# A change to a kernel

A Trainium2 kernel in Tile for eight cores. Each change is traced through the code before it is run; then its result is given, and at the end why.

## The reference

~~~python
import numpy as np
import jax
import jax.numpy as jnp
def _softmax(x, axis=-1):
    return jax.nn.softmax(x, axis=axis)
def _gelu(x):
    return jax.nn.gelu(x, approximate=True)
def _silu(x):
    return jax.nn.silu(x)
def _sigmoid(x):
    return jax.nn.sigmoid(x)
def _layernorm(x, axis=-1, eps=1e-5):
    m = jnp.mean(x, axis=axis, keepdims=True)
    v = jnp.var(x, axis=axis, keepdims=True)
    return (x - m) / jnp.sqrt(v + eps)
def _scatter_add(tgt, idx, src, axis=0):
    return tgt.at[idx].add(src)
def _segment_sum(src, seg, n):
    return jax.ops.segment_sum(src, seg, n)
kernel_name = 'mk_rec_standalone_d1_rec_724ae1'
def setup_float32(seed: int = 0):
    np.random.seed(seed)
    _w = jnp.asarray
    def _rec_inputs():
        import jax
        import jax.numpy as jnp
        _rk = jax.random.key(0)
        r_feature_emb = 7.22013e-05 + 1.00017 * jax.random.normal(jax.random.fold_in(_rk, 1), (4096, 32, 64), jnp.float32)
        return r_feature_emb
    r_feature_emb = _rec_inputs()
    def _L0_rec_setup():
        import jax, jax.numpy as jnp
        import numpy as np
        from itertools import combinations
        NUM_FIELDS = 32
        EMBED = 64
        PAIRS = np.array(list(combinations(range(NUM_FIELDS), 2)), dtype=np.int32)
        key = jax.random.key(0)
        k1, k2 = jax.random.split(key)
        feature_emb = jax.random.normal(k1, (4096, NUM_FIELDS, EMBED), dtype=jnp.float32)
        W = jax.random.normal(k2, (PAIRS.shape[0], EMBED, EMBED), dtype=jnp.float32) * (1.0 / np.sqrt(EMBED))
        return {'feature_emb': feature_emb, 'W': W}
    _L0_rec_all = _L0_rec_setup()
    _L0_rec_in = {k: v for k, v in _L0_rec_all.items() if k in ('W', )}
    del _L0_rec_all
    return {
        "r_feature_emb": r_feature_emb,
        "L0_rec_W": _L0_rec_in["W"],
    }
def reference_float32(r_feature_emb, L0_rec_W):
    import jax
    import jax.numpy as jnp
    def _L0_rec_ref(feature_emb, W):
        import jax, jax.numpy as jnp
        import numpy as np
        from itertools import combinations
        NUM_FIELDS = 32
        EMBED = 64
        PAIRS = np.array(list(combinations(range(NUM_FIELDS), 2)), dtype=np.int32)
        idx_i = jnp.asarray(PAIRS[:, 0])
        idx_j = jnp.asarray(PAIRS[:, 1])
        v_i = feature_emb[:, idx_i, :]
        v_j = feature_emb[:, idx_j, :]
        proj = jnp.einsum('bpe,pfe->bpf', v_i, W)
        return proj * v_j
    y = _L0_rec_ref(r_feature_emb, L0_rec_W)
    return y
_drawn_inputs = setup_float32
def setup_float32(seed=0):
    import zlib
    import numpy as np
    out = dict(_drawn_inputs(seed))
    spreads = {}
    factors = {}
    for name, (base, spread) in spreads.items():
        noise = np.random.default_rng([zlib.crc32(name.encode()), seed]).standard_normal(out[name].shape)
        drawn = base * np.exp(spread * noise) if base else spread * noise
        out[name] = jnp.asarray(drawn.astype(out[name].dtype))
    for name, factor in factors.items():
        out[name] = (out[name] * factor).astype(out[name].dtype)
    return out
def setup_inputs():
    return {k: jnp.asarray(v).astype(jnp.bfloat16) for k, v in setup_float32(0).items()}
def reference(**inputs):
    out = reference_float32(**{k: v.astype(jnp.float32) for k, v in inputs.items()})
    return jax.tree.map(lambda v: v.astype(jnp.bfloat16), out)
~~~

## The kernel

This version passes the check below.

~~~python
from contextlib import ExitStack
from concourse import bass, mybir
from concourse.libnrt import PhysicalAddress, get_dma_mask_from_physical, logical_to_physical_core_id
from concourse.masks import make_identity
NF = 32
E = 64
NP = 496
CP = 32
SUB = 8
HEAD = 2 * SUB
NEAR = HEAD + 1
NT = 4
NB = 3
LAG = 2
GROUPS = [list(range(8))]
OPENING = [(1, 2), (4, 5, 6), (3, 7)]
STEADY = [(1, 2, 5, 6), (3, 7, 4)]
LENDER = 4
FAR_LENDERS = (4, 5)
BORROWERS = (0, 1)
SIBLING = 1
FAR_ROUND = 2
BF = mybir.dt.bfloat16
F32 = mybir.dt.float32
ENG = mybir.EngineType
OFF = [i * (NF - 1) - i * (i - 1) // 2 for i in range(NF)]
def input_shard_spec():
    return {}
def segments(p0, p1):
    out = []
    for i in range(NF - 1):
        lo, hi = max(p0, OFF[i]), min(p1, OFF[i] + NF - 1 - i)
        if lo < hi:
            out.append((i, lo, hi, i + 1 + lo - OFF[i]))
    return out
def chip_cores(arm):
    me = arm.logical % 8
    return me, [logical_to_physical_core_id(arm.logical - me + r, arm.node_id_4) for r in range(8)]
def kernel(tc, ins, outs):
    nc = tc.nc
    x = ins["r_feature_emb"].rearrange("(h t b) f e -> h t b (f e)", t=NT, b=128)
    w = ins["L0_rec_W"].rearrange("p f e -> (p f) e")
    out = outs[0].rearrange("(k t b) p f -> k t b (p f)", b=128, t=NT)
    chunks = [(0, HEAD)] + [(p, p + CP) for p in range(HEAD, NP, CP)]
    rounds = [(c, t) for c in range(len(chunks)) for t in range(NT)]
    with (
        tc.sbuf_pool(name="const", bufs=1) as const,
        tc.sbuf_pool(name="wt", bufs=2) as wt_pool,
        tc.sbuf_pool(name="xt", bufs=4) as xt_pool,
        tc.sbuf_pool(name="stage", bufs=6) as st_pool,
        tc.sbuf_pool(name="slots", bufs=1) as sl_pool,
        tc.psum_pool(name="pt", bufs=2) as pt_pool,
        tc.psum_pool(name="pm", bufs=3) as pm_pool,
        tc.manual_schedule(engines={ENG.SP, ENG.PE, ENG.Activation, ENG.DVE, ENG.Pool}),
        ExitStack() as stack,
    ):
        slots = [[None] + [sl_pool.tile([128, CP * E], BF, name=f"slot{b}_{p}") for p in range(1, 8)] for b in range(NB)]
        wns = [const.tile([128, (b - a) // SUB, 4, E], BF, name=f"wn{a}") for a, b in chunks]
        far = const.tile([128, NT, (NF - NEAR) * E], BF, name="far")
        cc = stack.enter_context(
            tc.collective(
                replica_groups=GROUPS,
                shared_outs=[s[:] for sl in slots for s in sl[1:]] + [wn[:] for wn in wns[1:]] + [far[:]],
                sems=3 + NB + len(OPENING) + (NB - 1) * len(STEADY),
                alternate_barrier_sems=True,
            )
        )
        books, done, credit, pool = cc.sems[0], cc.sems[1:3], cc.sems[3 : 3 + NB], cc.sems[3 + NB :]
        landed = [[pool.pop() for _ in (STEADY if b else OPENING)] for b in range(NB)]
        def arrivals(rnd):
            return STEADY if rnd else OPENING
        warm = const.tile([128, 1], BF, name="warm")
        nc.vector.memset(warm[:], 0.0)
        nc.scalar.copy(warm[:], warm[:])
        ident = const.tile([128, 128], BF, name="ident")
        make_identity(nc, ident[:])
        xs = [const.tile([128, NEAR * E], BF, name=f"x{t}") for t in range(NT)]
        near = NEAR * E
        first = (SUB + 1) * E
        share = NT // len(FAR_LENDERS)
        loan_x = const.tile([128, share, (NF - NEAR) * E], BF, name="loan_x")
        def load_w(c, **kw):
            p0, p1 = chunks[c]
            src = w[p0 * E : p1 * E, :].rearrange("(u q s) e -> q u (s e)", q=128, s=4)
            nc.sync.dma_start(out=wns[c][:].rearrange("q u s e -> q u (s e)"), in_=src, **kw)
        def load_far(h):
            nc.sync.dma_start(out=far[:], in_=x[h][:, :, near:].rearrange("t b c -> b t c"))
        def load_x(h, t, a, b):
            nc.sync.dma_start(out=xs[t][:, a:b], in_=x[h, t][:, a:b])
        def field(t, i, n=1):
            src, lo = (xs[t][:], i) if i < NEAR else (far[:, t, :], i - NEAR)
            return src[:, lo * E : (lo + n) * E]
        load_w(0)
        for arm in tc.SwitchCoreId([ENG.SP], n=128):
            h = arm.logical % 8
            load_x(h, 0, 0, first)
            load_x(h, 0, first, near)
            for t in range(1, NT):
                load_x(h, t, 0, near)
            if h in FAR_LENDERS:
                u = share * FAR_LENDERS.index(h)
                nc.sync.dma_start(
                    out=loan_x[:], in_=x[SIBLING, u : u + share, :, near:].rearrange("t b c -> b t c")
                )
            elif h == 0:
                load_far(h)
        pid = nc.sync.partition_id()
        root = pid == 0
        reader = pid > BORROWERS[-1]
        load_w(1, cond=reader)
        def flip_w(c, wt, u, m, copies):
            ps = pt_pool.tile([E, 8, 128], BF, name="ps")
            for k in range(m):
                for s in range(4):
                    nc.tensor.transpose(ps[:, 4 * k + s, :], wns[c][:, u + k, s, :], ident[:])
            for k in range(m):
                copies[k](
                    wt[:, (u + k) * 512 : (u + k + 1) * 512].rearrange("e (q s) -> e q s", s=4),
                    ps[:, 4 * k : 4 * k + 4, :].rearrange("e s q -> e q s"),
                )
        def flip_x(c, t, copy):
            fields = [i for i, *_ in segments(*chunks[c])]
            ps = pt_pool.tile([E, 8, 128], BF, name="ps")
            xt = xt_pool.tile([E, 8, 128], BF, name="xt")
            for k, i in enumerate(fields):
                nc.tensor.transpose(ps[:, k, :], field(t, i), ident[:])
            copy(xt[:, : len(fields), :], ps[:, : len(fields), :])
            return xt, fields[0]
        def project(c, xt, i0, wt, pm, h, b):
            p0, p1 = chunks[c]
            for i, lo, hi, j in segments(b, b + SUB):
                nc.tensor.matmul(
                    pm[:, (lo - h) * E : (hi - h) * E],
                    xt[:, i - i0, :],
                    wt[:, (lo - p0) * E : (hi - p0) * E],
                    start=True,
                    stop=True,
                )
        def scale(c, t, st, pm, h, a, b):
            p0, p1 = chunks[c]
            for i, lo, hi, j in segments(a, b):
                cut = min(max(lo + NEAR - j, lo), hi)
                for u, v in ((lo, cut), (cut, hi)):
                    if u < v:
                        nc.vector.tensor_mul(
                            st[:, (u - p0) * E : (v - p0) * E],
                            pm[:, (u - h) * E : (v - h) * E],
                            field(t, j + u - lo, v - u),
                        )
        def store(k, c, t, src, a, b):
            p0, p1 = chunks[c]
            nc.sync.dma_start(
                out=out[k, t][:, a * E : b * E], in_=src[:, (a - p0) * E : (b - p0) * E], cond=root
            )
        stages = []
        def loan(rnd, q):
            c = rnd // NT + 1
            due = rnd % NT == 2 if q else rnd == 0 or rnd > NT and rnd % NT == 1
            return c if due and c < len(chunks) else None
        def lendings(rnd, me):
            sends = []
            for q in BORROWERS:
                c = loan(rnd, q)
                if c and me == LENDER:
                    sends.append((q, wns[c][:], wns[c][:]))
            if rnd == FAR_ROUND and me in FAR_LENDERS:
                u = share * FAR_LENDERS.index(me)
                sends.append((SIBLING, far[:, u : u + share, :], loan_x[:]))
            return sends
        def settle(rnd):
            for arm in tc.SwitchCoreId([ENG.Pool], n=128):
                me, phys = chip_cores(arm)
                if me:
                    used = [stages[rnd][:]]
                    n = get_dma_mask_from_physical(arm.pa.phys, phys[0]).bit_count()
                    for q, _, src in lendings(rnd, me):
                        used.append(src)
                        n += get_dma_mask_from_physical(arm.pa.phys, phys[q]).bit_count()
                    cc.wait_inc(done[rnd % 2], n, acquire_for_writing=used, block_collective=True)
                elif rnd >= NB:
                    cc.wait_inc(done[rnd % 2], 7, block_collective=True)
        def exchange(rnd):
            c, t = rounds[rnd]
            p0, p1 = chunks[c]
            cols = (p1 - p0) * E
            buf = rnd % NB
            sl = slots[buf]
            st = stages[rnd]
            lent = loan(rnd, 0)
            for arm in tc.SwitchCoreId([ENG.Pool], n=128):
                me, phys = chip_cores(arm)
                def path(r):
                    to = PhysicalAddress.from_phys(phys[r], node_id=arm.node_id_4)
                    return to, get_dma_mask_from_physical(arm.pa.phys, phys[r])
                to, mask = path(0 if me else 1)
                late = loan(rnd - 1, SIBLING) if rnd else None
                if me == SIBLING and late:
                    lenders = [p for p in range(8) for _ in lendings(rnd - 1, p)]
                    n = sum(get_dma_mask_from_physical(phys[p], phys[me]).bit_count() for p in lenders)
                    got = [wns[late][:]] + ([far[:]] if rnd - 1 == FAR_ROUND else [])
                    cc.wait_inc(books, n, acquire=got, block_collective=True)
                if me:
                    (group,) = [g for g, who in enumerate(arrivals(rnd)) if me in who]
                    if rnd >= NB:
                        cc.wait_inc(credit[buf], 1, block_collective=True)
                    cc.remote_dma(
                        sl[me][:, :cols],
                        st[:, :cols],
                        remote_sem=landed[buf][group],
                        local_sem=done[rnd % 2],
                        dma_engine_mask=mask,
                        pid=to.pnc,
                        routing_id=to.rid,
                    )
                    for q, dst, src in lendings(rnd, me):
                        to, mask = path(q)
                        cc.remote_dma(
                            dst,
                            src,
                            remote_sem=books if q else landed[buf][group],
                            local_sem=done[rnd % 2],
                            dma_engine_mask=mask,
                            pid=to.pnc,
                            routing_id=to.rid,
                        )
                else:
                    if rnd >= NB:
                        signals, free = [], 0xFFFF
                        for p in range(1, 8):
                            to, mask = path(p)
                            bit = mask & free & -(mask & free)
                            free &= ~bit
                            signals.append(
                                bass.RemoteDMATransfer(
                                    srcs=[],
                                    dsts=[bass.Dst(None, rid=to.rid, pnc=to.pnc, write_sem=credit[buf].sem)],
                                    dma_engine_mask=bit,
                                )
                            )
                        nc.gpsimd.clobber_nop([nc.gpsimd.lower_ap(s[:]) for s in sl[1:]])
                        cc.remote_dma_fused(signals, local_sem=done[rnd % 2])
                    elif rnd == 0:
                        cc.wait_entry_barrier(synchronizes=[])
                    for g, who in enumerate(arrivals(rnd)):
                        n = sum(
                            get_dma_mask_from_physical(phys[p], phys[0]).bit_count() * (2 if lent and p == LENDER else 1)
                            for p in who
                        )
                        got = [sl[p][:] for p in who] + ([wns[lent][:]] if lent and LENDER in who else [])
                        cc.wait_inc(landed[buf][g], n, acquire=got)
        def drain(rnd, who):
            c, t = rounds[rnd]
            for p in who:
                store(p, c, t, slots[rnd % NB][p], *chunks[c])
        near_peers, *others = OPENING
        order = {1: [(0, near_peers)], 3: [(1, who) for who in STEADY] + [(2, STEADY[0])], 4: [(2, STEADY[1])]}
        for k in range(3, len(rounds)):
            order.setdefault(min(k + LAG, len(rounds) - 1), []).extend((k, who) for who in arrivals(k))
        wt = None
        pieces = [0, 1, *range(len(rounds) - 6, len(rounds))]
        for rnd, (c, t) in enumerate(rounds):
            p0, p1 = chunks[c]
            n = (p1 - p0) // SUB
            if rnd == 0:
                wt = wt_pool.tile([E, CP * E], BF, name="wt")
                flip_w(c, wt, 0, 1, [nc.scalar.copy])
                flips = [flip_x(c, t, nc.vector.tensor_copy)]
                flip_w(c, wt, 1, 1, [nc.vector.tensor_copy])
            elif t == 0:
                wt = wt_pool.tile([E, CP * E], BF, name="wt")
                for u in range(0, n, 2):
                    flip_w(c, wt, u, 2, [nc.scalar.copy] * 2)
            if 0 < rnd < len(rounds) - 1:
                flips.append(flip_x(*rounds[rnd + 1], nc.scalar.copy))
            xt, i0 = flips[rnd]
            st = st_pool.tile([128, CP * E], BF, name="st")
            stages.append(st)
            step = 2 * SUB if c else SUB
            for h in range(p0, p1, step):
                pm = pm_pool.tile([128, 2 * SUB * E], F32, name="pm")
                for b in range(h, h + step, SUB):
                    project(c, xt, i0, wt, pm, h, b)
                if rnd == 0 and h == p0:
                    flips.append(flip_x(*rounds[1], nc.scalar.copy))
                scale(c, t, st, pm, h, h, h + step)
                if rnd in pieces:
                    store(0, c, t, st, h, h + step)
            if rnd not in pieces:
                store(0, c, t, st, p0, p1)
            if rnd >= 2:
                settle(rnd - 2)
            if rnd == NB:
                for who in others:
                    drain(0, who)
            exchange(rnd)
            if rnd == 2:
                for arm in tc.SwitchCoreId([ENG.SP], n=128):
                    h = arm.logical % 8
                    if h not in BORROWERS:
                        load_far(h)
            if 2 <= rnd - 1 < len(chunks):
                load_w(rnd - 1, cond=reader)
            for k, who in order.get(rnd, ()):
                drain(k, who)
        for k in range(len(rounds) - 2, len(rounds)):
            settle(k)
~~~

## The check

Each version is built for the chip and then run in the instruction-level simulator with its race detector on. The run must end, and the outputs must be finite and agree with the reference within bounds. A version can fail by a data race, a semaphore race, a deadlock, NaN or inf, wrong values, a read of memory that it has not written, or a refusal by the build. The simulator fills memory that was never written with NaN and refuses most reads of bytes that still belong to an earlier tile. Tile gives a tile its slot at its first write; tiles of one tag take their slots in the order in which the code first writes them, while other ready work may be reordered; a deadlock over slots is found when the kernel is built. The race detector takes semaphore waits and drains, with what follows from them, as order. Queue order serves between TensorE's matmuls and transposes, except in the row-tile case below; on another engine it does not order a compute instruction's write after an earlier compute instruction's read, whatever the distance. It also counts as data races, when nothing orders them, two engines on one PSUM bank and 32-partition quadrant, reads included; two matmuls from different row tiles of one tiling mode into one bank and quadrant; and two Pool instructions in which different Q7 cores both read or both write the same 16 partitions, the cores being counted from each operand's start partition. A wait on an engine's compute instruction covers its earlier compute instructions. Most reads of SBUF or PSUM bytes last written under another tensor's name are refused, padding included.

## Change 1, to the kernel above

~~~diff
--- before.py
+++ after.py
@@ -97,12 +97,7 @@
             load_x(h, 0, first, near)
             for t in range(1, NT):
                 load_x(h, t, 0, near)
-            if h in FAR_LENDERS:
-                u = share * FAR_LENDERS.index(h)
-                nc.sync.dma_start(
-                    out=loan_x[:], in_=x[SIBLING, u : u + share, :, near:].rearrange("t b c -> b t c")
-                )
-            elif h == 0:
+            if h == 0:
                 load_far(h)
         pid = nc.sync.partition_id()
         root = pid == 0
@@ -167,6 +162,17 @@
                 u = share * FAR_LENDERS.index(me)
                 sends.append((SIBLING, far[:, u : u + share, :], loan_x[:]))
             return sends
+        def receive(rnd):
+            late = loan(rnd, SIBLING)
+            if not late:
+                return
+            for arm in tc.SwitchCoreId([ENG.Pool], n=128):
+                me, phys = chip_cores(arm)
+                if me == SIBLING:
+                    lenders = [p for p in range(8) for _ in lendings(rnd, p)]
+                    n = sum(get_dma_mask_from_physical(phys[p], phys[me]).bit_count() for p in lenders)
+                    got = [wns[late][:]] + ([far[:]] if rnd == FAR_ROUND else [])
+                    cc.wait_inc(books, n, acquire=got, block_collective=True)
         def settle(rnd):
             for arm in tc.SwitchCoreId([ENG.Pool], n=128):
                 me, phys = chip_cores(arm)
@@ -193,12 +199,6 @@
                     to = PhysicalAddress.from_phys(phys[r], node_id=arm.node_id_4)
                     return to, get_dma_mask_from_physical(arm.pa.phys, phys[r])
                 to, mask = path(0 if me else 1)
-                late = loan(rnd - 1, SIBLING) if rnd else None
-                if me == SIBLING and late:
-                    lenders = [p for p in range(8) for _ in lendings(rnd - 1, p)]
-                    n = sum(get_dma_mask_from_physical(phys[p], phys[me]).bit_count() for p in lenders)
-                    got = [wns[late][:]] + ([far[:]] if rnd - 1 == FAR_ROUND else [])
-                    cc.wait_inc(books, n, acquire=got, block_collective=True)
                 if me:
                     (group,) = [g for g, who in enumerate(arrivals(rnd)) if me in who]
                     if rnd >= NB:
@@ -289,6 +289,8 @@
                 store(0, c, t, st, p0, p1)
             if rnd >= 2:
                 settle(rnd - 2)
+            if rnd:
+                receive(rnd - 1)
             if rnd == NB:
                 for who in others:
                     drain(0, who)
@@ -296,6 +298,11 @@
             if rnd == 2:
                 for arm in tc.SwitchCoreId([ENG.SP], n=128):
                     h = arm.logical % 8
+                    if h in FAR_LENDERS:
+                        u = share * FAR_LENDERS.index(h)
+                        nc.sync.dma_start(
+                            out=loan_x[:], in_=x[SIBLING, u : u + share, :, near:].rearrange("t b c -> b t c")
+                        )
                     if h not in BORROWERS:
                         load_far(h)
             if 2 <= rnd - 1 < len(chunks):
~~~

### Trace

1. The hunks in order.
   - Hunk 1 drops the startup DMA into `loan_x` on cores 4 and 5 (SP queue). It leaves `if h == 0: load_far(h)`.
   - Hunk 2 adds `receive(rnd)`: a Pool wait on `books` for core 1, acquiring `wns[late]` and, in one round, `far`.
   - Hunk 3 removes the same wait from `exchange`, where it stood for `rnd - 1`.
   - Hunk 4 calls `receive(rnd - 1)` after `settle(rnd - 2)` and before `drain(0, who)` and `exchange(rnd)`.
   - Hunk 5 puts the `loan_x` DMA inside `if rnd == 2:`, after `exchange(rnd)`, on SP.
   - No pool, tag, shape, PSUM bank or semaphore count changes, and `loan_x` keeps its declaration in `const`.

2. Start with hunk 1: who else writes `loan_x`? It is declared by `loan_x = const.tile([128, share, (NF - NEAR) * E], BF, name="loan_x")`. With share = 4 // 2 = 2 and 15 fields of 64, a row is 2 × 960 bf16 = 3840 bytes. The names in the printed code are the declaration, the DMA and the `sends.append((SIBLING, far[:, u : u + share, :], loan_x[:]))` line. It is not in `shared_outs`, so no peer writes it. The moved DMA is therefore its only writer, and the place of that DMA decides everything for it.

3. Branch change in hunk 1: formerly `elif h == 0`, now `if h == 0`. Cores 4 and 5 were never 0, so core 0 alone still loads `far` at the start. Cores 2 to 7 load theirs after `exchange(2)`, and core 1 receives its own over the link. The set of `far` writers is unchanged.

4. Hunks 2 to 4: is the `books` wait the same wait? In the old code `late = loan(rnd - 1, SIBLING) if rnd else None`, and the wait came before any send of `exchange(rnd)`. In the new code `if rnd: receive(rnd - 1)` computes `loan(rnd, SIBLING)` with the argument already lowered by one. For rnd = 3 the argument is 2: 2 % 4 == 2, c = 1, lenders are core 4 twice (the `wns[1]` block and its `far` half) and core 5 once. The count n is the same sum of mask bits, and `got` is `wns[1]` and `far`.

5. A middle trip and the last. For rnd = 7 the argument is 6: c = 2, lender 4 once, `got` = `wns[2]`. For rnd = 63 the argument is 62: c = 62 // 4 + 1 = 16, and there are 1 + 480 / 32 = 16 chunks, so `c < len(chunks)` fails and nothing is waited for. At rnd = 1 and 2 the arguments 0 and 1 give remainders 0 and 1, so there is no wait. The waits pair one to one with the rounds that send to core 1.

6. Does the new position of the wait move it on Pool? The Pool work in order is `settle(rnd - 2)`, `receive(rnd - 1)`, `exchange(rnd)`. The `drain(0, who)` between the last two only issues `nc.sync.dma_start`, which is SP. On Pool the wait keeps its neighbours: after the settle, before the sends. The split into its own `SwitchCoreId` block changes no count. Consumers of `wns[1]` and `far` on core 1 begin with round 4 (or with `flip_x` and `flip_w` for it), all after the acquire. This part holds by the lines quoted.

7. Hunk 5: when is `loan_x` read? In `lendings`, `if rnd == FAR_ROUND and me in FAR_LENDERS:` with `FAR_ROUND = 2`. Its caller in `exchange(rnd)` is `for q, dst, src in lendings(rnd, me): ... cc.remote_dma(dst, src, ...)`. So the send out of `loan_x` is written in the code of `exchange(2)`, on Pool, on cores 4 and 5.

8. Order of the loop body at rnd = 2: stores, `settle(0)`, `receive(1)` (nothing), `exchange(2)`, then `if rnd == 2:` with the `dma_start(out=loan_x[:], ...)`. The send therefore precedes the load in program order, not the other way round. Can a dependency turn this round? Dependencies follow the order of the traced accesses: a read traced first can only make the later write wait for it. Nothing in the code makes Pool wait for the SP DMA that comes afterwards.

9. Could an earlier write still give the bytes? Rounds 0 and 1 contain no `loan_x` access. The startup `SwitchCoreId` arm for cores 4 and 5 now holds only `load_x` calls. So at `exchange(2)` the 3840 bytes per partition on cores 4 and 5 have never been written under that name; the tile has not even had its first write, which is what gives it a slot.

10. What follows if the send were allowed: core 1 would take those bytes into `far`, both halves, t = 0, 1 from core 4 and t = 2, 3 from core 5. It would use them from chunk 1 on, where pair 16 has j = 17, the first field of `far`. Never-written memory is NaN in the simulator, so `far` on core 1 would then hold NaN. That is later than the read itself.

11. A second suspicion: the late DMA overwrites `loan_x` while the send may be in flight. Its completion is collected in `settle(2)`, which runs at rnd = 4 through `acquire_for_writing=used`, after the SP load has been issued. The Trainium skill's DMA page says the completion semaphore is the ordering an author has. How the builder holds a write against an unsettled send is not shown, so a race there is possible, not certain, and comes after the bad read.

12. Other work at rnd = 2: cores 4 and 5 now issue `loan_x` and then `load_far` on SP. Both are plain loads from HBM to SBUF, legal on SP, with the same shapes as before.

13. Weighing. The moved `books` wait holds. The moved `loan_x` load is behind its only reader in the program, on every schedule, with no other writer. The first fault should be the read of `loan_x` before any write by the remote DMA on cores 4 and 5 in round 2. NaN in `far` on core 1, or a race with the late load, rank behind it. The forecast is a refused read of unwritten memory.

Verdict before the run: it reads memory that it has not written, or goes out of bounds (chance of passing: 3 in 100).

### Result

The version read memory that it had not written, or went out of bounds.

~~~text
concourse.bass_interp.WorkerFailure: Worker process crashed during simulation: 5 (exit code 1), 6 (exit code 1)
Worker 5 raised RuntimeError: Attempt to read data for sbuf tensor loan_x_171 (id: 50) accessed memory that's uninitialized
(The other workers' errors are in this exception's `raised`, and on stderr.)
~~~

## Trying a fix

Steps 8 and 9 found this fault: worker 5's `loan_x_171` is `loan_x` on core 5, a far lender, read uninitialized by the send. A repair must write the load ahead of `exchange(2)`; a place just before it keeps the load out of the startup.

~~~diff
--- before.py
+++ after.py
@@ -292,4 +292,12 @@
             if rnd:
                 receive(rnd - 1)
+            if rnd == FAR_ROUND:
+                for arm in tc.SwitchCoreId([ENG.SP], n=128):
+                    h = arm.logical % 8
+                    if h in FAR_LENDERS:
+                        u = share * FAR_LENDERS.index(h)
+                        nc.sync.dma_start(
+                            out=loan_x[:], in_=x[SIBLING, u : u + share, :, near:].rearrange("t b c -> b t c")
+                        )
             if rnd == NB:
                 for who in others:
@@ -299,9 +307,4 @@
                 for arm in tc.SwitchCoreId([ENG.SP], n=128):
                     h = arm.logical % 8
-                    if h in FAR_LENDERS:
-                        u = share * FAR_LENDERS.index(h)
-                        nc.sync.dma_start(
-                            out=loan_x[:], in_=x[SIBLING, u : u + share, :, near:].rearrange("t b c -> b t c")
-                        )
                     if h not in BORROWERS:
                         load_far(h)
~~~

The send in `exchange(2)` now follows the load in the trace, so Pool waits for that DMA on cores 4 and 5. The new risk is a cycle: SP reaches the load behind `drain(0, near_peers)`, which needs only round 0, and behind stores of round 2 that need DVE, so none closes. No count or space changes. The separate `receive` switch, which the first fault may have hidden, keeps its Pool order and its sums; a small doubt remains there. Chance of passing: 88 in 100.

The patched version passed the check.

The patch cures the fault: the run confirms that the load now precedes the send, and that `receive` runs with it. No run tested `receive` alone, and the patched version was not run on a chip. "`loan_x` on core 5" is not shown: workers 5 and 6 failed and the lenders are cores 4 and 5, so worker 5 is likely core 4. Given up is the place behind `exchange(2)`; the end of round 1 would serve too.

## Why change 1 failed

The deciding rule is in the code and the message: a tile that no peer writes must be written, earlier in the code, before a `remote_dma` reads it. A write traced later cannot hold back a read that stands above it. Before change 1 the startup load in the arm for `FAR_LENDERS` protected the send.

By the code a chip could be harmed too: core 1 could take stale SBUF bytes as fields 17 to 31.

The trace in hindsight. The forecast was right, and by the real cause. Steps 7 to 9 decided it, and they hold.

One clause of step 6 is false: `flip_x` for round 4 is written in the body of round 3, above `receive(2)`, and so before the acquire. It does no harm, because chunk 1 flips only fields 0 and 1, which lie in `xs`, and so reads neither `wns[1]` nor `far`.

Step 11 left open a race of the late load with the send in flight. The failing run stopped before it could show this. The patched version does not have it: its one write of `loan_x` comes before the send. Step 11 also rested on builder behaviour that is not printed, and said so. The patched version keeps `receive`, which agrees with steps 4 and 5 and with the order on Pool in step 6.

To carry over. When a load is moved from the start-up into a round loop, find the first access that reads that buffer, a send included, and check that the load is traced before it: above it in the body of the same round, or anywhere in an earlier round.
